# A change to a kernel

A Trainium2 kernel in Tile for eight cores. Each change is traced through the code before it is run; then its result is given, and at the end why.

## The inputs

From the reference program:

~~~python
kernel_name = 'mk_vit_tower_d1_tok_img768_r4_a41bc5'
~~~

The reference program's inputs, by name, type and shape, before any split over the cores:

~~~text
x: bfloat16 [16, 3, 96, 96]
L0_tok_conv_w: bfloat16 [192, 3, 16, 16]
L0_tok_conv_b: bfloat16 [192]
L0_tok_pos_table: bfloat16 [1024, 192]
L0_attn_w_in: bfloat16 [576, 192]
L0_attn_w_out: bfloat16 [192, 192]
L0_ffn_Wg: bfloat16 [128, 192]
L0_ffn_e_bias: bfloat16 [128]
L0_ffn_W_gate_up: bfloat16 [128, 192, 928]
L0_ffn_W_down: bfloat16 [128, 464, 192]
L0_ffn_Wsg: bfloat16 [192, 928]
L0_ffn_Wsu: bfloat16 [192, 928]
L0_ffn_Wsd: bfloat16 [928, 192]
~~~

## The kernel

This version passes the check below.

~~~python
import contextlib
import numpy as np
import ml_dtypes
import concourse.bass as bass
from concourse import mybir
F32 = mybir.dt.float32
BF = mybir.dt.bfloat16
HF = mybir.dt.float16
I16 = mybir.dt.int16
I32 = mybir.dt.int32
ALU = mybir.AluOpType
ACT = mybir.ActivationFunctionType
AX = mybir.AxisListType
ALL8 = ("core_a", "core_b", "hbm")
NT = 6
CH = 96
T = 72
TP = 80
def input_shard_spec():
    return {"x": (ALL8, None, None, None)}
def _consts():
    bf = ml_dtypes.bfloat16
    ca = np.eye(128, dtype=np.float32)
    cb = np.zeros((128, 632), np.float32)
    cb[:, 0:128] = np.triu(np.ones((128, 128)), 0)
    cb[:, 128:256] = 1.0
    for r in range(8):
        cb[r, 256 + 16 * r:256 + 16 * r + 16] = 1.0
    cb[:, 384:480] = np.arange(1, 97)[None, :]
    cb[:, 480] = np.arange(128)
    for h in range(6):
        cb[16 * h:16 * h + 16, 481 + h] = 1.0
    for img in range(2):
        for a in range(6):
            for b in range(6):
                row = (a % 3) * 27 + (b // 3) * 16 + (b % 3) * 5
                cb[row, 488 + 72 * (a // 3) + img * 36 + a * 6 + b] = 1.0
    cb[81, 488:560] = 1.0
    jt = np.zeros((8, 128, NT), np.float32)
    for p in range(8):
        jt[p] = (p + 1 + 8 * np.arange(NT))[None, :]
    return ca.astype(bf), cb.astype(bf), jt
def kernel(tc, ins, outs):
    nc = tc.nc
    ca_np, cb_np, jt_np = _consts()
    ca_d = nc.inline_tensor(ca_np, name="cst_a")
    cb_d = nc.inline_tensor(cb_np, name="cst_b")
    jt_d = nc.inline_tensor(jt_np, name="cst_j")
    V, S, P, G, Q = nc.vector, nc.scalar, nc.tensor, nc.gpsimd, nc.sync
    with contextlib.ExitStack() as es:
        sb = es.enter_context(tc.sbuf_pool(name="sb", bufs=1))
        ev1 = sb.tile([1, 8, 4], F32, name="ev1")
        ev2 = sb.tile([1, 8], F32, name="ev2")
        ev3 = sb.tile([1, 8, 8], F32, name="ev3")
        ev4 = sb.tile([1, 8], F32, name="ev4")
        ev5 = sb.tile([1, 8], F32, name="ev5")
        ev6 = sb.tile([96, 8, 12], F32, name="ev6")
        ev7 = sb.tile([96, 8, 4], F32, name="ev7")
        x2all = sb.tile([128, 5, 192], BF, name="x2all")
        wpall = sb.tile([128, 8, 82], BF, name="wpall")
        wwall = sb.tile([128, 8, 80], BF, name="wwall")
        rcv = sb.tile([TP, 8, 192], BF, name="rcv")
        fin = sb.tile([36, 8, 2, 192], BF, name="fin")
        x = ins["x"]
        ptab = ins["L0_tok_pos_table"]
        wgu_d, wd_d = ins["L0_ffn_W_gate_up"], ins["L0_ffn_W_down"]
        xs = sb.tile([96, 12, 96], BF, name="xs")
        def load_x(eng, b, c, sft):
            eng.dma_start(out=xs[32 * c + sft:32 * c + 32:2, 6 * b:6 * b + 6, 0:96 - 8 * sft],
                          in_=x[b, c].rearrange("(f k) w -> k f w", k=16)[:, :, 8 * sft:96])
        posA = sb.tile([82, 192], BF, name="posA")
        posB = sb.tile([81, 192], BF, name="posB")
        def load_pos(eng, k):
            src = ptab[k * 512:k * 512 + 480, :].rearrange("(l r) c -> l r c", r=160)[:, 0:27, :]
            eng.dma_start(out=(posB if k else posA)[0:81, :], in_=src)
        man = tc.manual_schedule(engines={mybir.EngineType.PE, mybir.EngineType.Activation, mybir.EngineType.DVE, mybir.EngineType.Pool})
        man.__enter__()
        dum = sb.tile([1, 4], F32, name="dum")
        V.memset(dum[:], 0.0)
        wz = sb.tile([128, 512], BF, name="wz")
        V.memset(wz[:], 0.0)
        cw = sb.tile([96, 2, 768], BF, name="cw")
        ca = sb.tile([128, 128], BF, name="ca")
        cb = sb.tile([128, 632], BF, name="cb")
        win = sb.tile([96, 6, 192], BF, name="win")
        wout = sb.tile([96, 2, 192], BF, name="wout")
        Q.dma_start(out=cw[:], in_=ins["L0_tok_conv_w"].rearrange("(t p) c k q -> p t (c k q)", p=96))
        S.dma_start(out=ca[:], in_=ca_d[:, :])
        load_x(G, 0, 0, 0)
        load_x(S, 0, 1, 0)
        S.activation(out=dum[0:1, 2:3], in_=dum[0:1, 3:4], func=ACT.Sqrt)
        Q.dma_start(out=win[:], in_=ins["L0_attn_w_in"].rearrange("(p t) c -> p t c", t=6))
        load_x(G, 0, 0, 1)
        load_x(Q, 0, 1, 1)
        load_x(G, 0, 2, 0)
        load_x(Q, 1, 1, 0)
        load_x(G, 0, 2, 1)
        load_x(Q, 1, 1, 1)
        load_x(G, 1, 0, 0)
        load_x(Q, 1, 2, 0)
        load_x(G, 1, 0, 1)
        load_x(G, 1, 2, 1)
        Q.dma_start(out=cb[:], in_=cb_d[:, :])
        load_pos(G, 0)
        load_pos(Q, 1)
        Q.dma_start(out=posA[81:82, :], in_=ins["L0_tok_conv_b"].rearrange("(o c) -> o c", o=1))
        Q.dma_start(out=wout[:], in_=ins["L0_attn_w_out"].rearrange("(p t) c -> p t c", t=2))
        wg = sb.tile([128, 192], BF, name="wg")
        Q.dma_start(out=wg[:], in_=ins["L0_ffn_Wg"][:, :])
        ebias = sb.tile([T, 128], BF, name="ebias")
        Q.dma_start(out=ebias[:], in_=ins["L0_ffn_e_bias"].rearrange("(o c) -> o c", o=1).broadcast_to([T, 128]))
        jcol = sb.tile([128, NT], F32, name="jcol")
        pid = Q.partition_id()
        Q.dma_start(out=jcol[:], in_=jt_d[bass.ds(pid, 1)].rearrange("o p j -> (o p) j"))
        wsg = sb.tile([96, 2, 928], BF, name="wsg")
        Q.dma_start(out=wsg[:], in_=ins["L0_ffn_Wsg"].rearrange("(k p) f -> p k f", k=2))
        wsu = sb.tile([96, 2, 928], BF, name="wsu")
        Q.dma_start(out=wsu[:], in_=ins["L0_ffn_Wsu"].rearrange("(k p) f -> p k f", k=2))
        wsd = sb.tile([116, 4, 384], BF, name="wsd")
        Q.dma_start(out=wsd[:], in_=ins["L0_ffn_Wsd"].rearrange("(a p b) f -> p a (b f)", a=4, b=2))
        cc = es.enter_context(tc.collective(
            replica_groups=[list(range(8))],
            shared_outs=[ev1[:], ev2[:], ev3[:], ev4[:], ev5[:], ev6[:], ev7[:], x2all[:], wpall[:], wwall[:], rcv[:], fin[:]], sems=12))
        sems = list(cc.sems)
        def xchg(k, out, in_, **kw):
            inc = cc.remote_dma_broadcast_einops(out, in_, remote_sem=sems[k], **kw)
            return lambda: cc.wait_inc(sems[k], inc, acquire=[out])
        idb = ca[:]
        tri = cb[:, 0:128]
        oneb = cb[:, 128:256]
        rind = cb[0:8, 256:384]
        slot = cb[:, 384:480]
        iotae = cb[:, 480:481]
        oha = cb[0:82, 488:560]
        ohb = cb[0:81, 560:632]
        onef = sb.tile([1, 128], F32, name="onef")
        V.memset(onef[:], 1.0 / 127.0)
        o127 = sb.tile([1, 128], F32, name="o127")
        V.memset(o127[:], 127.0)
        n1024 = sb.tile([128, 1], F32, name="n1024")
        V.memset(n1024[:], -1024.0)
        thr2 = sb.tile([128, 2], F32, name="thr2")
        V.memset(thr2[:, 0:1], 0.5)
        V.memset(thr2[:, 1:2], 96.5)
        eps5 = sb.tile([128, 1], F32, name="eps5")
        V.memset(eps5[:], 1e-5)
        vpad = sb.tile([96, 2, 2, 128], BF, name="vpad")
        V.memset(vpad[:], 0.0)
        apad = sb.tile([108, 4, 2, 64], BF, name="apad")
        V.memset(apad[:], 0.0)
        VM = sb.tile([128, 4, 384], BF, name="VM")
        V.memset(VM[:], 0.0)
        st1 = sb.tile([128, 4], F32, name="st1")
        V.memset(st1[:], 1e-8)
        st3 = sb.tile([128, 8], F32, name="st3")
        V.memset(st3[:], 3.0e38)
        x2b = sb.tile([TP, 192], BF, name="x2b")
        V.memset(x2b[:], 0.0)
        wp_ = sb.tile([128, 82], BF, name="wp_")
        V.memset(wp_[:], -1024.0)
        ww_ = sb.tile([128, 80], BF, name="ww_")
        V.memset(ww_[:], 0.0)
        oneT = sb.tile([128, T], F32, name="oneT")
        V.memset(oneT[:], 1.0)
        chs = sb.tile([T, 130], F32, name="chs")
        V.memset(chs[:], 3.0e38)
        idft = sb.tile([128, 128], F32, name="idft")
        G.tensor_copy(out=idft[:], in_=ca[:])
        idf = idft[:]
        hmt = sb.tile([96, 6], F32, name="hmt")
        G.tensor_copy(out=hmt[:], in_=cb[0:96, 481:487])
        with tc.psum_pool(name="psA", bufs=1) as ps:
            def ptile(shape, dt=F32, tag="tp", bufs=3):
                return ps.tile(shape, dt, tag=tag, bufs=bufs, name=tag)
            wps = ptile([128, 512], F32, "ht", 1)
            def heat(n, cols=256):
                for _ in range(n):
                    P.matmul(wps[:, 0:cols], lhsT=wz[:, 0:128], rhs=wz[:, 0:cols], start=True, stop=True)
            heat(7, 512)
            def colred(st, n, op, name):
                tp = ptile([n, 128], F32, "st", 2)
                P.transpose(tp[:], st, idf)
                r = sb.tile([n, 1], F32, name=name)
                V.tensor_reduce(out=r[:], in_=tp[:], op=op, axis=AX.X)
                return r
            def bcred(row, mul, f, op, name, n=8):
                o = ptile([128, n * f], F32, "st", 2)
                P.matmul(o[:], lhsT=mul[:], rhs=row, start=True, stop=True)
                g = sb.tile([128, f], F32, name=name)
                V.tensor_reduce(out=g[:], in_=o[:].rearrange("p (r f) -> p f r", r=n), op=op, axis=AX.X)
                return g
            def recip(a, n, name):
                r = sb.tile([128, n], F32, name=name)
                V.reciprocal(out=r[:], in_=a)
                return r
            cwp = sb.tile([96, 8, 2, 96], BF, name="cwp")
            cwv = cw[:].rearrange("p t (r m) -> p m t r", m=8)
            V.tensor_copy(out=cwp[:, 0:4], in_=cwv[:, 0:4])
            V.tensor_copy(out=cwp[:, 4:8], in_=cwv[:, 4:8])
            sw = sb.tile([128, 2], F32, name="sw")
            isw = sb.tile([128, 2], F32, name="isw")
            def wmax(i):
                tpw = ptile([1, 96], F32, "st", 2)
                P.transpose(tpw[:], wmx[:, i:i + 1], idf[0:96, 0:96])
                wm = sb.tile([1, 1], F32, name=f"wm{i}")
                V.tensor_reduce(out=wm[:], in_=tpw[:], op=ALU.max, axis=AX.X)
                return wm
            def wscale(i, wm):
                wb = ptile([128, 1], F32, "st", 2)
                P.matmul(wb[:], lhsT=onef[:], rhs=wm[:], start=True, stop=True)
                V.tensor_scalar(out=sw[:, i:i + 1], in0=wb[:], scalar1=1e-8 / 127.0, scalar2=None, op0=ALU.max)
                V.reciprocal(out=isw[:, i:i + 1], in_=sw[:, i:i + 1])
            wmx = sb.tile([96, 2], F32, name="wmx")
            V.tensor_reduce(out=wmx[:, 0:1], in_=win[:].rearrange("p a b -> p (a b)"), op=ALU.max, axis=AX.X, apply_absolute_value=True)
            cT = sb.tile([96, 8, 192], BF, name="cT")
            for g4 in range(2):
                tp = ptile([96, 4, 192], BF)
                for kk in range(4):
                    for t in range(2):
                        P.transpose(tp[:, kk, t * 96:t * 96 + 96], cwp[:, g4 * 4 + kk, t], idb[0:96, 0:96])
                (V.tensor_copy if g4 % 2 else S.copy)(out=cT[:, g4 * 4:g4 * 4 + 4, :], in_=tp[:])
            wraw = []
            for c in range(2):
                tp = ptile([96, 6, 96], BF)
                for t in range(6):
                    P.transpose(tp[:, t, :], win[:, t, c * 96:c * 96 + 96], idb[0:96, 0:96])
                wr = sb.tile([96, 576], BF, name=f"wraw{c}")
                S.copy(out=wr[:].rearrange("k (p t) -> k t p", t=6), in_=tp[:])
                wraw.append(wr)
                if c == 0:
                    wm0 = wmax(0)
            heat(2)
            wscale(0, wm0)
            heat(5)
            xsf = xs[:].rearrange("p r w -> p (r w)")
            hps = ptile([T, 192], F32, "mm", 2)
            for k in range(8):
                P.matmul(hps[:], lhsT=xsf[:, k::16], rhs=cT[:, k, :], start=(k == 0), stop=False)
            P.matmul(hps[:], lhsT=ohb, rhs=posB[:], start=False, stop=False)
            P.matmul(hps[:], lhsT=oha, rhs=posA[:], start=False, stop=True)
            wq = [sb.tile([96, 576], I16, name=f"wq{c}") for c in range(2)]
            wT = [sb.tile([96, 576], HF, name=f"wT{c}") for c in range(2)]
            V.tensor_scalar(out=wq[0][:], in0=wraw[0][:], scalar1=isw[0:96, 0:1], scalar2=None, op0=ALU.mult)
            S.activation(out=wq[1][:], in_=wraw[1][:], func=ACT.Copy, scale=isw[0:96, 0:1])
            V.tensor_copy(out=wT[0][:], in_=wq[0][:])
            V.tensor_scalar(out=st1[96:128, 0:3], in0=isw[96:128, 0:1].to_broadcast([32, 3]), scalar1=1e-8, scalar2=None, op0=ALU.mult)
            h0 = sb.tile([T, 192], F32, name="h0")
            st_ln = sb.tile([T, 6], F32, name="st_ln")
            mv_ln = sb.tile([T, 2], F32, name="mv_ln")
            V.bn_stats(out=st_ln[:], in_=hps[:])
            V.bn_aggr(out=mv_ln[:], in_=st_ln[:])
            sd_ln = sb.tile([T, 1], F32, name="sd_ln")
            S.activation(out=sd_ln[:], in_=mv_ln[:, 1:2], func=ACT.Sqrt, bias=eps5[0:T, :])
            xT = sb.tile([96, 2, T], F32, name="xT")
            xh = sb.tile([96, 2, T], HF, name="xh")
            xo = sb.tile([96, 2, T], HF, name="xo")
            heat(10)
            V.tensor_copy(out=wT[1][:], in_=wq[1][:])
            rs_ln = sb.tile([T, 1], F32, name="rs_ln")
            V.reciprocal(out=rs_ln[:], in_=sd_ln[:])
            xl = sb.tile([T, 192], F32, name="xl")
            V.tensor_scalar(out=xl[:], in0=hps[:], scalar1=mv_ln[:, 0:1], scalar2=rs_ln[:], op0=ALU.subtract, op1=ALU.mult)
            tpx = ptile([96, 2, T], F32)
            for c in range(2):
                P.transpose(tpx[:, c, :], xl[:, c * 96:c * 96 + 96], idf[0:T, 0:T])
            heat(2)
            V.tensor_copy(out=xh[:], in_=tpx[:])
            V.tensor_tensor(out=xo[:], in0=tpx[:], in1=xh[:], op=ALU.subtract)
            V.tensor_reduce(out=st1[0:96, 3:4], in_=tpx[:].rearrange("p a b -> p (a b)"), op=ALU.max, axis=AX.X, apply_absolute_value=True)
            S.copy(out=h0[:], in_=hps[:])
            S.copy(out=xT[:], in_=tpx[:])
            woq = sb.tile([96, 2, 2, 96], I16, name="woq")
            woT = sb.tile([96, 2, 192], BF, name="woT")
            qkq = ptile([96, 2, T], F32)
            qkk = ptile([96, 2, T], F32, "mm", 2)
            qkv = ptile([96, 2, T], F32, "mm", 2)
            for i, dst in enumerate((qkq, qkk, qkv)):
                for n, (c, xx) in enumerate(((0, xh), (1, xh), (0, xo), (1, xo))):
                    for t in range(2):
                        p0 = 96 * (2 * i + t)
                        P.matmul(dst[:, t, :], lhsT=wT[c][:, p0:p0 + 96], rhs=xx[:, c, :],
                                 start=(n == 0 and t == 0), stop=(n == 3), skip_group_check=True)
            tpo = ptile([96, 2, 2, 96], BF)
            for c in range(2):
                for t in range(2):
                    P.transpose(tpo[:, c, t, :], wout[:, t, c * 96:c * 96 + 96], idb[0:96, 0:96])
            S.activation(out=dum[0:1, 2:3], in_=sd_ln[0:1, 0:1], func=ACT.Exp, scale=0.0)
            wgT = sb.tile([96, 2, 128], F32, name="wgT")
            for i, dst in enumerate((qkq, qkk, qkv)):
                V.tensor_reduce(out=st1[0:96, i:i + 1], in_=dst[:].rearrange("p t n -> p (t n)"), op=ALU.max, axis=AX.X, apply_absolute_value=True)
            m1 = colred(st1[:], 4, ALU.max, "m1")
            e1 = ev1[:].rearrange("o r p -> o (r p)")
            w = xchg(0, e1, m1[:], repeat="R p f -> S f (R p)")
            V.tensor_reduce(out=wmx[:, 1:2], in_=wout[:].rearrange("p a b -> p (a b)"), op=ALU.max, axis=AX.X, apply_absolute_value=True)
            w4 = sb.tile([128, 1], F32, name="w4")
            V.tensor_scalar(out=w4[:], in0=sw[:, 0:1], scalar1=sw[:, 0:1], scalar2=0.25, op0=ALU.mult, op1=ALU.mult)
            r4 = recip(w4[:], 1, "r4")
            V.tensor_scalar(out=r4[:], in0=r4[:], scalar1=1e-8, scalar2=None, op0=ALU.mult)
            heat(9)
            w()
            g1 = bcred(e1, onef, 4, ALU.max, "g1")
            f1 = recip(g1[:], 4, "f1")
            tqs = [sb.tile([96, 2, T], I16, name=f"tq{i}") for i in range(3)]
            qm = sb.tile([96, 2, 2, 6, 36], BF, name="qm")
            tq0 = tqs[0][:].rearrange("p c (i n) -> p c i n", i=2)
            ki = sb.tile([96, 2, T], BF, name="ki")
            S.activation(out=tqs[1][:], in_=qkk[:], func=ACT.Copy, scale=f1[0:96, 1:2])
            V.tensor_scalar(out=tqs[0][:], in0=qkq[:], scalar1=f1[0:96, 0:1], scalar2=None, op0=ALU.mult)
            for h in range(3):
                V.tensor_scalar(out=qm[:, :, :, h, :], in0=tq0, scalar1=hmt[:, h:h + 1], scalar2=None, op0=ALU.mult)
            V.tensor_copy(out=ki[:], in_=tqs[1][:])
            S.activation(out=qm[:, :, :, 5, :], in_=tq0, func=ACT.Copy, scale=hmt[:, 5:6])
            for h in (3, 4):
                V.tensor_scalar(out=qm[:, :, :, h, :], in0=tq0, scalar1=hmt[:, h:h + 1], scalar2=None, op0=ALU.mult)
            S.activation(out=tqs[2][:], in_=qkv[:], func=ACT.Copy, scale=f1[0:96, 2:3])
            st2 = sb.tile([128, 1], F32, name="st2")
            V.tensor_scalar(out=st2[:], in0=f1[:, 0:1], scalar1=f1[:, 1:2], scalar2=r4[:], op0=ALU.mult, op1=ALU.mult)
            heat(12)
            sp = ptile([108, 8, 36], F32, "mm", 2)
            for t3 in range(2):
                for c in range(2):
                    for i in range(2):
                        P.matmul(sp[:, (c * 2 + i) * 2 + t3, :], lhsT=qm[:, c, i, 3 * t3:3 * t3 + 3, :].rearrange("p h n -> p (h n)"),
                                 rhs=ki[:, c, 36 * i:36 * i + 36], start=True, stop=True)
            V.tensor_reduce(out=st2[0:108, :], in_=sp[:].rearrange("p a b -> p (a b)"), op=ALU.max, axis=AX.X, apply_absolute_value=True)
            heat(3)
            m2 = colred(st2[:], 1, ALU.max, "m2")
            w = xchg(1, ev2[:], m2[:], repeat="R p f -> S p (R f)")
            for d in range(2):
                V.tensor_copy(out=vpad[:, :, :, 64 * d:64 * d + 36], in_=tqs[2][:].rearrange("p c (i n) -> p c i n", i=2))
            rowm = sb.tile([108, 8], F32, name="rowm")
            V.tensor_reduce(out=rowm[:], in_=sp[:], op=ALU.max, axis=AX.X)
            sqk = sb.tile([128, 1], F32, name="sqk")
            V.tensor_scalar(out=sqk[:], in0=g1[:, 0:1], scalar1=g1[:, 1:2], scalar2=w4[:], op0=ALU.mult, op1=ALU.mult)
            heat(3)
            vt = ptile([128, 4, 96], F32, "mm", 2)
            for c in range(2):
                for i in range(2):
                    P.matmul(vt[:, c * 2 + i, :], lhsT=vpad[:, c, i, :], rhs=idb[0:96, 0:96], start=True, stop=True)
            S.copy(out=VM[0:36, :, 0:336].rearrange("p b (i s) -> p b i s", s=112)[:, :, :, 0:16],
                   in_=vt[0:36, :, 0:48].rearrange("p b (i d) -> p b i d", d=16))
            S.copy(out=VM[64:100, :, 48:384].rearrange("p b (i s) -> p b i s", s=112)[:, :, :, 0:16],
                   in_=vt[64:100, :, 48:96].rearrange("p b (i d) -> p b i d", d=16))
            wm1 = wmax(1)
            heat(1)
            w()
            g2 = bcred(ev2[:], onef, 1, ALU.max, "g2")
            f2 = recip(g2[:], 1, "f2")
            ss = sb.tile([128, 1], F32, name="ss")
            S1 = sb.tile([108, 8, 36], I16, name="S1")
            Ex = sb.tile([108, 8, 36], F32, name="Ex")
            rmx = sb.tile([108, 8], I16, name="rmx")
            H = [slice(0, 4), slice(4, 8)]
            V.tensor_scalar(out=rmx[:], in0=rowm[:], scalar1=f2[0:108, :], scalar2=None, op0=ALU.mult)
            V.tensor_scalar(out=S1[:, H[0]], in0=sp[:, H[0]], scalar1=f2[0:108, :], scalar2=None, op0=ALU.mult)
            V.tensor_scalar(out=ss[:], in0=g2[:], scalar1=sqk[:], scalar2=None, op0=ALU.mult)
            V.tensor_tensor(out=S1[:, H[0]], in0=S1[:, H[0]], in1=rmx[:, H[0]].unsqueeze(2).to_broadcast([108, 4, 36]), op=ALU.subtract)
            S.activation(out=Ex[:, H[0]], in_=S1[:, H[0]], func=ACT.Exp, scale=ss[0:108, :])
            V.tensor_scalar(out=S1[:, H[1]], in0=sp[:, H[1]], scalar1=f2[0:108, :], scalar2=None, op0=ALU.mult)
            V.tensor_tensor(out=S1[:, H[1]], in0=S1[:, H[1]], in1=rmx[:, H[1]].unsqueeze(2).to_broadcast([108, 4, 36]), op=ALU.subtract)
            S.activation(out=Ex[:, H[1]], in_=S1[:, H[1]], func=ACT.Exp, scale=ss[0:108, :])
            heat(16)
            for hf in H:
                V.tensor_reduce(out=st3[0:108, hf], in_=Ex[:, hf], op=ALU.add, axis=AX.X)
            m3 = colred(st3[:], 8, ALU.min, "m3")
            heat(5)
            e3 = ev3[:].rearrange("o r p -> o (r p)")
            w = xchg(2, e3, m3[:], repeat="R p f -> S f (R p)")
            rs = sb.tile([108, 8], F32, name="rs")
            V.reciprocal(out=rs[:], in_=st3[0:108, :])
            V.tensor_tensor(out=Ex[:], in0=Ex[:], in1=rs[:].unsqueeze(2).to_broadcast([108, 8, 36]), op=ALU.mult)
            wscale(1, wm1)
            s1v = sb.tile([128, 1], F32, name="s1v")
            V.tensor_scalar(out=s1v[:], in0=g1[:, 2:3], scalar1=sw[:, 0:1], scalar2=None, op0=ALU.mult)
            rv8 = recip(s1v[:], 1, "rv8")
            V.tensor_scalar(out=rv8[:], in0=rv8[:], scalar1=1e-8, scalar2=None, op0=ALU.mult)
            heat(4)
            w()
            f3 = bcred(e3, o127, 1, ALU.min, "f3", 64)
            tp = ptile([128, 4, 108], BF)
            aT = sb.tile([128, 4, 108], BF, name="aT")
            st4 = sb.tile([128, 1], F32, name="st4")
            heat(5)
            for q2 in range(2):
                V.tensor_scalar(out=apad[:, 2 * q2:2 * q2 + 2, :, 0:36], in0=Ex[:, 4 * q2:4 * q2 + 4].rearrange("p (b t) k -> p b t k", t=2),
                                scalar1=f3[0:108, :], scalar2=128.0, op0=ALU.mult, op1=ALU.add)
                for b in (2 * q2, 2 * q2 + 1):
                    P.transpose(tp[:, b, :], apad[:, b].rearrange("p t k -> p (t k)"), idb[0:108, 0:108])
            V.tensor_scalar(out=st4[:], in0=f3[:], scalar1=rv8[:], scalar2=None, op0=ALU.mult)
            V.tensor_scalar(out=aT[:], in0=tp[:], scalar1=-128.0, scalar2=None, op0=ALU.add)
            heat(4)
            cp = ptile([96, 2, T], F32, "mm", 2)
            for c in range(2):
                for i in range(2):
                    for h in range(3):
                        P.matmul(cp[:, c, 36 * i:36 * i + 36], lhsT=VM[:, c * 2 + i, h * 96:h * 96 + 96],
                                 rhs=aT[:, c * 2 + i, h * 36:h * 36 + 36], start=(h == 0), stop=(h == 2))
            V.tensor_reduce(out=st4[0:96, :], in_=cp[:].rearrange("p a b -> p (a b)"), op=ALU.max, axis=AX.X, apply_absolute_value=True)
            heat(4)
            m4 = colred(st4[:], 1, ALU.max, "m4")
            w = xchg(3, ev4[:], m4[:], repeat="R p f -> S p (R f)")
            V.tensor_scalar(out=woq[:], in0=tpo[:], scalar1=isw[0:96, 1:2], scalar2=None, op0=ALU.mult)
            V.tensor_copy(out=woT[:].rearrange("k c (p t) -> k c t p", t=2), in_=woq[:])
            sa = recip(f3[:], 1, "sa")
            sav = sb.tile([128, 1], F32, name="sav")
            V.tensor_scalar(out=sav[:], in0=sa[:], scalar1=s1v[:], scalar2=sw[:, 1:2], op0=ALU.mult, op1=ALU.mult)
            rav = recip(sav[:], 1, "rav")
            V.tensor_scalar(out=rav[:], in0=rav[:], scalar1=1e-8, scalar2=None, op0=ALU.mult)
            heat(10)
            w()
            g4 = bcred(ev4[:], onef, 1, ALU.max, "g4")
            f4 = recip(g4[:], 1, "f4")
            ct = sb.tile([96, 2, T], I16, name="ct")
            V.tensor_scalar(out=ct[:], in0=cp[:], scalar1=f4[0:96, :], scalar2=None, op0=ALU.mult)
            ci = sb.tile([96, 2, T], BF, name="ci")
            V.tensor_copy(out=ci[:], in_=ct[:])
            st5 = sb.tile([128, 1], F32, name="st5")
            V.tensor_scalar(out=st5[:], in0=f4[:], scalar1=rav[:], scalar2=None, op0=ALU.mult)
            S.activation(out=dum[0:1, 0:1], in_=f4[0:1, :], func=ACT.Sqrt)
            heat(9)
            yp = ptile([96, 2, T], F32, "mm", 2)
            for t in range(2):
                for c in range(2):
                    P.matmul(yp[:, t, :], lhsT=woT[:, c, t * 96:t * 96 + 96], rhs=ci[:, c, :], start=(c == 0), stop=(c == 1))
            V.tensor_reduce(out=st5[0:96, :], in_=yp[:].rearrange("p a b -> p (a b)"), op=ALU.max, axis=AX.X, apply_absolute_value=True)
            heat(4)
            m5 = colred(st5[:], 1, ALU.max, "m5")
            w = xchg(4, ev5[:], m5[:], repeat="R p f -> S p (R f)")
            sco = sb.tile([128, 1], F32, name="sco")
            V.tensor_scalar(out=sco[:], in0=g4[:], scalar1=sav[:], scalar2=None, op0=ALU.mult)
            xq = sb.tile([96, 2, T], F32, name="xq")
            xqh = sb.tile([96, 2, T], I16, name="xqh")
            V.tensor_scalar(out=xqh[:], in0=xT[:], scalar1=f1[0:96, 3:4], scalar2=None, op0=ALU.mult)
            V.tensor_scalar(out=xq[:], in0=xqh[:], scalar1=g1[0:96, 3:4], scalar2=None, op0=ALU.mult)
            wgm = sb.tile([128, 6], F32, name="wgm")
            V.bn_stats(out=wgm[:], in_=wg[:])
            wgv = sb.tile([128, 2], F32, name="wgv")
            V.bn_aggr(out=wgv[:], in_=wgm[:])
            wgc = sb.tile([128, 192], F32, name="wgc")
            V.tensor_scalar(out=wgc[:], in0=wg[:], scalar1=wgv[:, 0:1], scalar2=None, op0=ALU.subtract)
            heat(10)
            w()
            g5 = bcred(ev5[:], onef, 1, ALU.max, "g5")
            f5 = recip(g5[:], 1, "f5")
            sy = sb.tile([128, 1], F32, name="sy")
            r = sb.tile([96, 2, T], F32, name="r")
            yq = sb.tile([96, 2, T], I16, name="yq")
            V.tensor_scalar(out=yq[:], in0=yp[:], scalar1=f5[0:96, :], scalar2=None, op0=ALU.mult)
            V.tensor_scalar(out=sy[:], in0=g5[:], scalar1=sco[:], scalar2=None, op0=ALU.mult)
            V.tensor_scalar(out=r[:], in0=yq[:], scalar1=sy[0:96, :], scalar2=None, op0=ALU.mult)
            V.tensor_tensor(out=r[:], in0=r[:], in1=xq[:], op=ALU.add)
            tpg = ptile([96, 2, 128], F32)
            for k in range(2):
                P.transpose(tpg[:, k, :], wgc[:, 96 * k:96 * k + 96], idf)
            S.copy(out=wgT[:], in_=tpg[:])
            st6 = sb.tile([96, 12], F32, name="st6")
            for c in range(2):
                V.bn_stats(out=st6[:, 6 * c:6 * c + 6], in_=r[:, c, :])
            w = xchg(5, ev6[:], st6[:], repeat="R p f -> S p R f")
            st7 = sb.tile([96, 4], F32, name="st7")
            V.tensor_reduce(out=st7[:, 0:2], in_=r[:], op=ALU.max, axis=AX.X)
            V.tensor_reduce(out=st7[:, 2:4], in_=r[:], op=ALU.min, axis=AX.X)
            w7 = xchg(11, ev7[:], st7[:], repeat="R p f -> S p R f")
            w()
            mv = sb.tile([96, 2, 2], F32, name="mv")
            for c in range(2):
                V.bn_aggr(out=mv[:, c, :], in_=ev6[:, :, 6 * c:6 * c + 6])
            rs6 = sb.tile([96, 2], F32, name="rs6")
            sd6 = sb.tile([96, 2], F32, name="sd6")
            S.activation(out=sd6[:], in_=mv[:, :, 1], func=ACT.Sqrt, bias=eps5[0:96, :])
            w7()
            gx = sb.tile([96, 2], F32, name="gx")
            V.tensor_reduce(out=gx[:], in_=ev7[:, :, 0:2].rearrange("p r f -> p f r"), op=ALU.max, axis=AX.X)
            gn = sb.tile([96, 2], F32, name="gn")
            V.tensor_reduce(out=gn[:], in_=ev7[:, :, 2:4].rearrange("p r f -> p f r"), op=ALU.min, axis=AX.X)
            V.tensor_tensor(out=gx[:], in0=gx[:], in1=mv[:, :, 0], op=ALU.subtract)
            V.tensor_tensor(out=gn[:], in0=mv[:, :, 0], in1=gn[:], op=ALU.subtract)
            V.tensor_tensor(out=gx[:], in0=gx[:], in1=gn[:], op=ALU.max)
            V.reciprocal(out=rs6[:], in_=sd6[:])
            gs = sb.tile([96, 2], F32, name="gs")
            V.tensor_tensor(out=gs[:], in0=gx[:], in1=rs6[:], op=ALU.mult)
            heat(24)
            tp7 = ptile([1, 2, 96], F32, "st", 2)
            for c in range(2):
                P.transpose(tp7[:, c, :], gs[:, c:c + 1], idf[0:96, 0:96])
            rn = sb.tile([96, 2, T], F32, name="rn")
            V.tensor_scalar(out=rn[:, 0], in0=r[:, 0], scalar1=mv[:, 0, 0:1], scalar2=rs6[:, 0:1], op0=ALU.subtract, op1=ALU.mult)
            m7 = sb.tile([1, 1], F32, name="m7")
            V.tensor_reduce(out=m7[:], in_=tp7[:].rearrange("o c p -> o (c p)"), op=ALU.max, axis=AX.X)
            heat(3)
            b7 = ptile([128, 1], F32, "st", 2)
            P.matmul(b7[:], lhsT=onef[:], rhs=m7[:], start=True, stop=True)
            V.tensor_scalar(out=rn[:, 1], in0=r[:, 1], scalar1=mv[:, 1, 0:1], scalar2=rs6[:, 1:2], op0=ALU.subtract, op1=ALU.mult)
            heat(8)
            s7 = sb.tile([128, 1], F32, name="s7")
            V.tensor_scalar(out=s7[:], in0=b7[:], scalar1=1e-8 / 127.0, scalar2=None, op0=ALU.max)
            f7 = recip(s7[:], 1, "f7")
            rnh = sb.tile([96, 2, T], I16, name="rnh")
            V.tensor_scalar(out=rnh[:], in0=rn[:], scalar1=f7[0:96, :], scalar2=None, op0=ALU.mult)
            rq = sb.tile([96, 2, T], BF, name="rq")
            V.tensor_copy(out=rq[:], in_=rnh[:])
            hp = ptile([T, 192], F32, "mm", 2)
            for c in range(2):
                P.matmul(hp[:, 96 * c:96 * c + 96], lhsT=rq[:, c, :], rhs=idb[0:96, 0:96], start=True, stop=True)
            h1 = sb.tile([T, 192], F32, name="h1")
            V.scalar_tensor_tensor(out=h1[:], in0=hp[:], scalar=s7[0:T, :], in1=h0[:], op0=ALU.mult, op1=ALU.add)
            heat(3)
            tph = ptile([96, 2, T], F32)
            for k in range(2):
                P.transpose(tph[:, k, :], h1[:, 96 * k:96 * k + 96], idf[0:T, 0:T])
            st_l2 = sb.tile([T, 6], F32, name="st_l2")
            V.bn_stats(out=st_l2[:], in_=h1[:])
            mv_l2 = sb.tile([T, 2], F32, name="mv_l2")
            V.bn_aggr(out=mv_l2[:], in_=st_l2[:])
            sd_l2 = sb.tile([T, 1], F32, name="sd_l2")
            S.activation(out=sd_l2[:], in_=mv_l2[:, 1:2], func=ACT.Sqrt, bias=eps5[0:T, :])
            S.activation(out=dum[0:1, 0:1], in_=sd_l2[0:1, :], func=ACT.Sigmoid)
            h1T = sb.tile([96, 2, T], F32, name="h1T")
            V.tensor_copy(out=h1T[:], in_=tph[:])
            rs_l2 = sb.tile([T, 1], F32, name="rs_l2")
            V.reciprocal(out=rs_l2[:], in_=sd_l2[:])
            heat(5)
            lp = ptile([T, 128], F32, "mm", 2)
            for k in range(2):
                P.matmul(lp[:], lhsT=h1T[:, k, :], rhs=wgT[:, k, :], start=(k == 0), stop=(k == 1))
            V.tensor_scalar(out=x2b[0:T, :], in0=h1[:], scalar1=mv_l2[:, 0:1], scalar2=rs_l2[:], op0=ALU.subtract, op1=ALU.mult)
            heat(3)
            wx2 = xchg(6, x2all[:], x2b[:], repeat="R (t q) c -> S (R q) t c", sizes={"q": 16})
            tp = ptile([96, 2, T], BF)
            for k in range(2):
                P.transpose(tp[:, k, :], x2b[0:T, 96 * k:96 * k + 96], idb[0:T, 0:T])
            sig = sb.tile([T, 128], F32, name="sig")
            S.activation(out=sig[:], in_=lp[:], func=ACT.Sigmoid, scale=rs_l2[:])
            x2Tb = sb.tile([96, 2, T], BF, name="x2Tb")
            S.copy(out=x2Tb[:], in_=tp[:])
            heat(8)
            sint = sb.tile([116, 8, T], BF, name="sint")
            sgp, sup = [None, None], [None, None]
            def sh_gu(hf):
                gp = ptile([116, 4, CH], F32)
                up = ptile([116, 4, CH], F32)
                for w_, dst in ((wsg, gp), (wsu, up)):
                    for m in range(4):
                        st = (2 * hf + m // 2) * 232 + m % 2
                        for k in range(2):
                            P.matmul(dst[:, m, 0:T], lhsT=w_[:, k, st:st + 231:2], rhs=x2Tb[:, k, :], start=(k == 0), stop=(k == 1))
                sgp[hf], sup[hf] = gp, up
            def sh_act(hf):
                sg = sb.tile([116, 4, T], BF, name=f"ssg{hf}")
                S.activation(out=sg[:], in_=sgp[hf][:, :, 0:T], func=ACT.Silu)
                return sg
            S.activation(out=dum[0:1, 1:2], in_=sig[0:1, 0:1], func=ACT.Silu)
            V.tensor_tensor(out=chs[:, 0:128], in0=sig[:], in1=ebias[:], op=ALU.add)
            mx8 = sb.tile([T, 8], F32, name="mx8")
            V.max(out=mx8[:], in_=chs[:])
            rep = sb.tile([T, 130], F32, name="rep")
            V.match_replace(out=rep[:], in_to_replace=mx8[:], in_values=chs[:], imm_value=-3.0e38)
            msk = sb.tile([T, 128], BF, name="msk")
            V.tensor_tensor(out=msk[:], in0=rep[:, 0:128], in1=chs[:, 0:128], op=ALU.not_equal)
            sh_gu(0)
            tpm = ptile([128, T], BF, "st", 2)
            P.transpose(tpm[:], msk[:], idb[0:T, 0:T])
            big = sb.tile([128, T], F32, name="big")
            S.activation(out=big[:], in_=tpm[:], func=ACT.Identity, scale=1100.0, bias=n1024[:])
            cs = sb.tile([128, T], F32, name="cs")
            V.tensor_tensor_scan(out=cs[:], data0=oneT[:], data1=tpm[:], initial=0.0, op0=ALU.mult, op1=ALU.add)
            V.tensor_tensor(out=wp_[:, 0:T], in0=cs[:], in1=big[:], op=ALU.min)
            G.tensor_copy(out=wp_[:, 80:81], in_=cs[:, T - 1:T])
            wpo = xchg(7, wpall[:], wp_[:], repeat="R p f -> S p R f")
            sg0 = sh_act(0)
            wsel = sb.tile([T, 128], F32, name="wsel")
            wsum = sb.tile([T, 1], F32, name="wsum")
            V.scalar_tensor_tensor(out=wsel[:], in0=sig[:], scalar=1.0, in1=msk[:], op0=ALU.mult, op1=ALU.mult, accum_out=wsum[:])
            V.tensor_scalar(out=wsum[:], in0=wsum[:], scalar1=1e-20, scalar2=None, op0=ALU.add)
            V.reciprocal(out=wsum[:], in_=wsum[:])
            wselb = sb.tile([T, 128], BF, name="wselb")
            V.tensor_scalar(out=wselb[:], in0=wsel[:], scalar1=wsum[:], scalar2=2.5, op0=ALU.mult, op1=ALU.mult)
            heat(4)
            sh_gu(1)
            heat(4)
            tpw = ptile([128, T], BF, "st", 2)
            P.transpose(tpw[:], wselb[:], idb[0:T, 0:T])
            sg1 = sh_act(1)
            S.copy(out=ww_[:, 0:T], in_=tpw[:])
            www = xchg(8, wwall[:], ww_[:], repeat="R p f -> S p R f")
            V.tensor_tensor(out=sint[:, 0:4, :], in0=sup[0][:, :, 0:T], in1=sg0[:], op=ALU.mult)
            V.tensor_tensor(out=sint[:, 4:8, :], in0=sup[1][:, :, 0:T], in1=sg1[:], op=ALU.mult)
            hsh = sb.tile([T, 192], F32, name="hsh")
            wpo()
            cnt = wpall[:, :, 80]
            tot = sb.tile([128, 1], F32, name="tot")
            V.tensor_reduce(out=tot[:], in_=cnt, op=ALU.add, axis=AX.X)
            ab = sb.tile([128, 2], BF, name="ab")
            V.tensor_tensor(out=ab[:], in0=tot[:].to_broadcast([128, 2]), in1=thr2[:], op=ALU.is_gt)
            heat(7)
            ip = ptile([128, 2], F32, "st", 2)
            P.matmul(ip[:], lhsT=tri, rhs=ab[:], start=True, stop=False, skip_group_check=True)
            P.matmul(ip[:, 1:2], lhsT=oneb, rhs=ab[:, 0:1], start=False, stop=True, skip_group_check=True)
            ntp = ptile([1, 2], F32, "st", 2)
            P.matmul(ntp[:], lhsT=oneb[:, 0:1], rhs=ab[:], start=True, stop=True)
            inc = sb.tile([128, 8], F32, name="inc")
            V.tensor_tensor_scan(out=inc[:], data0=oneT[:, 0:8], data1=cnt, initial=0.0, op0=ALU.mult, op1=ALU.add)
            idx = sb.tile([128, 2], F32, name="idx")
            V.tensor_tensor(out=idx[:], in0=ip[:], in1=ab[:], op=ALU.mult)
            ysh = ptile([T, 192], F32, "mm", 2)
            def ysh_mm(ms):
                for m in ms:
                    P.matmul(ysh[:], lhsT=sint[:, m, :], rhs=wsd[:, m // 2, 192 * (m % 2):192 * (m % 2) + 192], start=(m == 0), stop=(m == 7))
            ysh_mm(range(3))
            sel = sb.tile([128, 2, NT], BF, name="sel")
            V.tensor_tensor(out=sel[:], in0=jcol[:].unsqueeze(1).to_broadcast([128, 2, NT]), in1=idx[:].unsqueeze(2).to_broadcast([128, 2, NT]), op=ALU.is_equal)
            ep = ptile([1, NT], F32, "st", 2)
            P.matmul(ep[:], lhsT=iotae, rhs=sel[:, 0, :], start=True, stop=False)
            P.matmul(ep[:], lhsT=iotae, rhs=sel[:, 1, :], start=False, stop=True)
            off = sb.tile([128, 8], BF, name="off")
            V.tensor_tensor(out=off[:], in0=inc[:], in1=cnt, op=ALU.subtract)
            s2 = sb.tile([128, 2, NT], BF, name="s2")
            V.tensor_tensor(out=s2[:, 0, :], in0=sel[:, 0, :], in1=sel[:, 1, :], op=ALU.add)
            V.tensor_scalar(out=s2[:, 1, :], in0=sel[:, 1, :], scalar1=-96.0, scalar2=None, op0=ALU.mult)
            ei = sb.tile([1, NT], I32, name="ei")
            V.tensor_copy(out=ei[:], in_=ep[:])
            wgu, wdn = [], []
            for j in range(NT):
                a = sb.tile([96, 2, 928], BF, name=f"wgu{j}")
                b = sb.tile([116, 2, 384], BF, name=f"wdn{j}")
                e = Q.value_load(ei[0:1, j:j + 1], min_val=0, max_val=127)
                for f0, f1_ in ((0, 464), (464, 928)) if j == 0 else ((0, 928),):
                    Q.dma_start(out=a[:, :, f0:f1_], in_=wgu_d[bass.ds(e, 1)].rearrange("o (k p) f -> p (o k) f", k=2)[:, :, f0:f1_])
                Q.dma_start(out=b[:], in_=wd_d[bass.ds(e, 1)].rearrange("o (a p b) f -> p (o a) (b f)", a=2, b=2))
                wgu.append(a)
                wdn.append(b)
            wmr0 = sb.tile([128, 5, 8, 16], BF, name="wmr0")
            S.copy(out=wmr0[:], in_=wpall[:, :, 0:80].rearrange("p r (t q) -> p t r q", q=16))
            heat(2)
            op_ = ptile([8, NT], F32, "st", 2)
            P.matmul(op_[:], lhsT=off[:], rhs=s2[:, 0, :], start=True, stop=False)
            P.matmul(op_[:], lhsT=oneb[:, 0:8], rhs=s2[:, 1, :], start=False, stop=True)
            offs = sb.tile([8, NT], BF, name="offs")
            V.tensor_copy(out=offs[:], in_=op_[:])
            pcp = ptile([128, 5, NT], F32, "st", 2)
            pc = sb.tile([128, 5, NT], F32, name="pc")
            pw = sb.tile([128, 5, NT], F32, name="pw")
            for t in range(5):
                P.matmul(pcp[:, t, :], lhsT=wmr0[:, t].rearrange("p r q -> p (r q)"), rhs=s2[:, 0, :], start=(t == 0), stop=False, skip_group_check=True)
            for t in range(5):
                P.matmul(pcp[:, t, :], lhsT=rind, rhs=offs[:], start=False, stop=True, skip_group_check=True)
            ysh_mm(range(3, 8))
            heat(2)
            V.tensor_copy(out=pc[:], in_=pcp[:])
            st_ = {}
            def mk_O(j):
                O = sb.tile([128, 5, CH], BF, name=f"O{j}")
                if j == 0:
                    for t in range(5):
                        V.tensor_scalar(out=O[:, t, :], in0=slot, scalar1=pc[:, t, j:j + 1], scalar2=None, op0=ALU.is_equal)
                else:
                    V.tensor_tensor(out=O[:], in0=slot.unsqueeze(1).to_broadcast([128, 5, CH]),
                                    in1=pc[:, :, j:j + 1].to_broadcast([128, 5, CH]), op=ALU.is_equal)
                st_[j] = {"O": O}
            def mk_D(j):
                D = sb.tile([128, 5, 128], BF, name=f"D{j}")
                V.tensor_tensor(out=D[:], in0=idb.unsqueeze(1).to_broadcast([128, 5, 128]),
                                in1=pw[:, :, j:j + 1].to_broadcast([128, 5, 128]), op=ALU.mult)
                st_[j]["D"] = D
            mk_O(0)
            nti = sb.tile([1, 2], F32, name="nti")
            V.tensor_copy(out=nti[:], in_=ntp[:])
            nt_i = sb.tile([1, 1], I32, name="nt_i")
            V.tensor_tensor(out=nt_i[:], in0=nti[:, 0:1], in1=nti[:, 1:2], op=ALU.add)
            www()
            wmr1 = sb.tile([128, 5, 8, 16], BF, name="wmr1")
            S.copy(out=wmr1[:], in_=wwall[:].rearrange("p r (t q) -> p t r q", q=16))
            pcw = ptile([128, 5, NT], F32, "st", 2)
            for t in range(5):
                P.matmul(pcw[:, t, :], lhsT=wmr1[:, t].rearrange("p r q -> p (r q)"), rhs=s2[:, 0, :], start=True, stop=True)
            heat(2)
            V.tensor_copy(out=pw[:], in_=pcw[:])
            V.tensor_tensor(out=hsh[:], in0=ysh[:], in1=h1[:], op=ALU.add)
            wx2()
        with tc.psum_pool(name="psB", bufs=1) as ps:
            def ptile(shape, dt, tag, bufs=1):
                return ps.tile(shape, dt, tag=tag, bufs=bufs, name=tag)
            acc = [ptile([128, 512], F32, f"acc{i}") for i in range(2)]
            def gather(j):
                O = st_[j]["O"]
                xg = ptile([96, 192], F32, "xg")
                for t in range(5):
                    for k in range(2):
                        P.matmul(xg[:, 96 * k:96 * k + 96], lhsT=x2all[:, t, 96 * k:96 * k + 96], rhs=O[:, t, :], start=(t == 0 and k == 0), stop=(t == 4),
                                 skip_group_check=True)
                xgs = sb.tile([96, 2, CH], BF, name=f"xgs{j}")
                V.tensor_copy(out=xgs[:].rearrange("p a b -> p (a b)"), in_=xg[:])
                st_[j].update(xgs=xgs)
            def transp(j):
                O, D = st_[j]["O"], st_[j]["D"]
                OT = sb.tile([CH, 5, 128], BF, name=f"OT{j}")
                ota = ptile([CH, 512], F32, "ot")
                for t in range(4):
                    P.matmul(ota[:, 128 * t:128 * t + 128], lhsT=O[:, t, :], rhs=D[:, t, :], start=(t == 0), stop=True, skip_group_check=True)
                otb = ptile([CH, 128], F32, "xg")
                P.matmul(otb[:], lhsT=O[:, 4, :], rhs=D[:, 4, :], start=True, stop=True)
                S.copy(out=OT[:, 0:4, :].rearrange("p a b -> p (a b)"), in_=ota[:])
                S.copy(out=OT[:, 4, :], in_=otb[:])
                st_[j]["OT"] = OT
            def gateup(j):
                xgs = st_[j]["xgs"]
                gp = ptile([116, 4, CH], F32, "g")
                up = ptile([116, 4, CH], F32, "u")
                for gi, dst in ((0, gp), (1, up)):
                    for m in range(4):
                        st = gi * 464 + (m // 2) * 232 + m % 2
                        for k in range(2):
                            P.matmul(dst[:, m, :], lhsT=wgu[j][:, k, st:st + 231:2], rhs=xgs[:, k, :], start=(k == 0), stop=(k == 1))
                sg = sb.tile([116, 4, CH], BF, name=f"sg{j}")
                S.activation(out=sg[:], in_=gp[:], func=ACT.Silu)
                it = sb.tile([116, 4, CH], BF, name=f"it{j}")
                V.tensor_tensor(out=it[:], in0=up[:], in1=sg[:], op=ALU.mult)
                st_[j]["it"] = it
            def down(j):
                it = st_[j]["it"]
                yp = ptile([CH, 200], F32, "y", 2)
                for m in range(4):
                    P.matmul(yp[:, 0:192], lhsT=it[:, m, :], rhs=wdn[j][:, m // 2, 192 * (m % 2):192 * (m % 2) + 192], start=(m == 0), stop=(m == 3))
                ys = sb.tile([CH, 192], BF, name=f"ys{j}")
                S.copy(out=ys[:], in_=yp[:, 0:192])
                st_[j]["ys"] = ys
            def combine(j):
                OT, ys = st_[j]["OT"], st_[j]["ys"]
                for t, b, o, c0, c1 in ((0, 0, 0, 0, 192), (1, 0, 192, 0, 192), (4, 0, 384, 0, 128), (2, 1, 0, 0, 192), (3, 1, 192, 0, 192), (4, 1, 384, 128, 192)):
                    P.matmul(acc[b][:, o:o + c1 - c0], lhsT=OT[:, t, :], rhs=ys[:, c0:c1], start=(j == 0 and o == 0), stop=True,
                             skip_group_check=True)
            NS = NT - 1
            gather(0)
            mk_D(0)
            transp(0)
            mk_O(1)
            for j in range(NS):
                gateup(j)
                if j:
                    combine(j - 1)
                if j + 1 < NS:
                    gather(j + 1)
                    mk_D(j + 1)
                down(j)
                if j + 1 < NS:
                    transp(j + 1)
                if j + 2 < NT:
                    mk_O(j + 2)
            mk_D(NS)
            combine(NS - 1)
            man.__exit__(None, None, None)
            nreg = nc.values_load(nt_i[0:1, 0:1], min_val=0, max_val=256)
            with tc.If(nreg > 8 * NS):
                j = NS
                gather(j)
                transp(j)
                gateup(j)
                down(j)
                combine(j)
            part = sb.tile([128, 5, 192], BF, name="part")
            V.tensor_copy(out=part[:, 0:2, :].rearrange("p a b -> p (a b)"), in_=acc[0][:, 0:384])
            S.copy(out=part[:, 2:4, :].rearrange("p a b -> p (a b)"), in_=acc[1][:, 0:384])
            V.tensor_copy(out=part[:, 4, 0:128], in_=acc[0][:, 384:512])
            S.copy(out=part[:, 4, 128:192], in_=acc[1][:, 384:448])
            w = xchg(9, rcv[:], part[:], rearrange="R (S q) t c -> S (t q) R c", sizes={"q": 16})
            hps = ptile([128, 512], F32, "ot")
            for _ in range(10):
                P.matmul(hps[:, 0:256], lhsT=wz[:, 0:128], rhs=wz[:, 0:256], start=True, stop=True)
            w()
            fp = ptile([TP, 192], F32, "xg")
            for r_ in range(8):
                P.matmul(fp[:], lhsT=idb[0:TP, 0:TP], rhs=rcv[:, r_, :], start=(r_ == 0), stop=(r_ == 7))
            ob = sb.tile([T, 192], BF, name="ob")
            V.tensor_tensor(out=ob[:], in0=fp[0:T, :], in1=hsh[:], op=ALU.add)
            w = xchg(10, fin[:], ob[:], repeat="R (p e) f -> S p R e f", sizes={"e": 2})
            w()
        Q.dma_start(out=outs[0].rearrange("b t f -> (b t) f").rearrange("(r p e) f -> p r (e f)", r=8, e=2),
                    in_=fin[:].rearrange("p r e f -> p r (e f)"))
~~~

## The check

Each version is built for the chip and then run in the instruction-level simulator with its race detector on. The run must end, and the outputs must be finite and agree with the reference within bounds. A version can fail by a data race, a semaphore race, a deadlock, NaN or inf, wrong values, a read of memory that it has not written, or a refusal by the build. The simulator fills memory that was never written with NaN and refuses most reads of bytes that still belong to an earlier tile. Tile gives a tile its slot at its first write; tiles of one tag take their slots in the order in which the code first writes them, while other ready work may be reordered; a deadlock over slots is found when the kernel is built. The race detector takes semaphore waits and drains, with what follows from them, as order. Queue order serves between TensorE's matmuls and transposes, except in the row-tile case below; on another engine it does not order a compute instruction's write after an earlier compute instruction's read, whatever the distance. It also counts as data races, when nothing orders them, two engines on one PSUM bank and 32-partition quadrant, reads included; two matmuls from different row tiles of one tiling mode into one bank and quadrant; and two Pool instructions in which different Q7 cores both read or both write the same 16 partitions, the cores being counted from each operand's start partition. A wait on an engine's compute instruction covers its earlier compute instructions. Most reads of SBUF or PSUM bytes last written under another tensor's name are refused, padding included.

## Change 1, to the kernel above

~~~diff
--- before.py
+++ after.py
@@ -619,6 +619,10 @@
             V.tensor_scalar(out=s2[:, 1, :], in0=sel[:, 1, :], scalar1=-96.0, scalar2=None, op0=ALU.mult)
             ei = sb.tile([1, NT], I32, name="ei")
             V.tensor_copy(out=ei[:], in_=ep[:])
+            nti = sb.tile([1, 2], F32, name="nti")
+            V.tensor_copy(out=nti[:], in_=ntp[:])
+            nt_i = sb.tile([1, 1], I32, name="nt_i")
+            V.tensor_tensor(out=nt_i[:], in0=nti[:, 0:1], in1=nti[:, 1:2], op=ALU.add)
             wgu, wdn = [], []
             for j in range(NT):
                 a = sb.tile([96, 2, 928], BF, name=f"wgu{j}")
@@ -632,6 +636,9 @@
             wmr0 = sb.tile([128, 5, 8, 16], BF, name="wmr0")
             S.copy(out=wmr0[:], in_=wpall[:, :, 0:80].rearrange("p r (t q) -> p t r q", q=16))
             heat(2)
+            www()
+            wmr1 = sb.tile([128, 5, 8, 16], BF, name="wmr1")
+            S.copy(out=wmr1[:], in_=wwall[:].rearrange("p r (t q) -> p t r q", q=16))
             op_ = ptile([8, NT], F32, "st", 2)
             P.matmul(op_[:], lhsT=off[:], rhs=s2[:, 0, :], start=True, stop=False)
             P.matmul(op_[:], lhsT=oneb[:, 0:8], rhs=s2[:, 1, :], start=False, stop=True)
@@ -642,10 +649,12 @@
             pw = sb.tile([128, 5, NT], F32, name="pw")
             for t in range(5):
                 P.matmul(pcp[:, t, :], lhsT=wmr0[:, t].rearrange("p r q -> p (r q)"), rhs=s2[:, 0, :], start=(t == 0), stop=False, skip_group_check=True)
+            pcw = ptile([128, 5, NT], F32, "st", 2)
+            for t in range(5):
+                P.matmul(pcw[:, t, :], lhsT=wmr1[:, t].rearrange("p r q -> p (r q)"), rhs=s2[:, 0, :], start=True, stop=True)
             for t in range(5):
                 P.matmul(pcp[:, t, :], lhsT=rind, rhs=offs[:], start=False, stop=True, skip_group_check=True)
             ysh_mm(range(3, 8))
-            heat(2)
             V.tensor_copy(out=pc[:], in_=pcp[:])
             st_ = {}
             def mk_O(j):
@@ -663,27 +672,10 @@
                                 in1=pw[:, :, j:j + 1].to_broadcast([128, 5, 128]), op=ALU.mult)
                 st_[j]["D"] = D
             mk_O(0)
-            nti = sb.tile([1, 2], F32, name="nti")
-            V.tensor_copy(out=nti[:], in_=ntp[:])
-            nt_i = sb.tile([1, 1], I32, name="nt_i")
-            V.tensor_tensor(out=nt_i[:], in0=nti[:, 0:1], in1=nti[:, 1:2], op=ALU.add)
-            www()
-            wmr1 = sb.tile([128, 5, 8, 16], BF, name="wmr1")
-            S.copy(out=wmr1[:], in_=wwall[:].rearrange("p r (t q) -> p t r q", q=16))
-            pcw = ptile([128, 5, NT], F32, "st", 2)
-            for t in range(5):
-                P.matmul(pcw[:, t, :], lhsT=wmr1[:, t].rearrange("p r q -> p (r q)"), rhs=s2[:, 0, :], start=True, stop=True)
-            heat(2)
-            V.tensor_copy(out=pw[:], in_=pcw[:])
-            V.tensor_tensor(out=hsh[:], in0=ysh[:], in1=h1[:], op=ALU.add)
             wx2()
-        with tc.psum_pool(name="psB", bufs=1) as ps:
-            def ptile(shape, dt, tag, bufs=1):
-                return ps.tile(shape, dt, tag=tag, bufs=bufs, name=tag)
-            acc = [ptile([128, 512], F32, f"acc{i}") for i in range(2)]
-            def gather(j):
+            g0p = ptile([96, 192], F32)
+            def gather_mm(j, xg):
                 O = st_[j]["O"]
-                xg = ptile([96, 192], F32, "xg")
                 for t in range(5):
                     for k in range(2):
                         P.matmul(xg[:, 96 * k:96 * k + 96], lhsT=x2all[:, t, 96 * k:96 * k + 96], rhs=O[:, t, :], start=(t == 0 and k == 0), stop=(t == 4),
@@ -691,6 +683,17 @@
                 xgs = sb.tile([96, 2, CH], BF, name=f"xgs{j}")
                 V.tensor_copy(out=xgs[:].rearrange("p a b -> p (a b)"), in_=xg[:])
                 st_[j].update(xgs=xgs)
+            heat(1)
+            V.tensor_tensor(out=hsh[:], in0=ysh[:], in1=h1[:], op=ALU.add)
+            V.tensor_copy(out=pw[:], in_=pcw[:])
+            gather_mm(0, g0p)
+            heat(7)
+        with tc.psum_pool(name="psB", bufs=1) as ps:
+            def ptile(shape, dt, tag, bufs=1):
+                return ps.tile(shape, dt, tag=tag, bufs=bufs, name=tag)
+            acc = [ptile([128, 512], F32, f"acc{i}") for i in range(2)]
+            def gather(j):
+                gather_mm(j, ptile([96, 192], F32, "xg"))
             def transp(j):
                 O, D = st_[j]["O"], st_[j]["D"]
                 OT = sb.tile([CH, 5, 128], BF, name=f"OT{j}")
@@ -730,23 +733,19 @@
                     P.matmul(acc[b][:, o:o + c1 - c0], lhsT=OT[:, t, :], rhs=ys[:, c0:c1], start=(j == 0 and o == 0), stop=True,
                              skip_group_check=True)
             NS = NT - 1
-            gather(0)
+            mk_O(1)
             mk_D(0)
-            transp(0)
-            mk_O(1)
             for j in range(NS):
                 gateup(j)
                 if j:
                     combine(j - 1)
                 if j + 1 < NS:
                     gather(j + 1)
-                    mk_D(j + 1)
+                transp(j)
                 down(j)
-                if j + 1 < NS:
-                    transp(j + 1)
+                mk_D(j + 1)
                 if j + 2 < NT:
                     mk_O(j + 2)
-            mk_D(NS)
             combine(NS - 1)
             man.__exit__(None, None, None)
             nreg = nc.values_load(nt_i[0:1, 0:1], min_val=0, max_val=256)
~~~

### Trace

1. The hunks in the diff's order.
 a. `nti` and `nt_i` move up to just after `ei`; they read PSUM tile `ntp` (tag "st", 2 slots).
 b. `www()` and the `wmr1` copy move up to just after `wmr0` and `heat(2)`; they touch semaphore 8, `wwall` and the ScalarE queue.
 c. `pcw` (tag "st") and its five matmuls move between the two `pcp` loops; one `heat(2)` goes.
 d. The old block is removed; `g0p` (tag "tp" of psA) is added, and `gather_mm` is split from `gather`.
 e. The order becomes `heat(1)`, `hsh`, the `pw` copy, `gather_mm(0, g0p)`, `heat(7)`, all inside psA.
 f. In psB, `gather(j)` passes an "xg" tile to `gather_mm`.
 g. The expert loop is reordered: `mk_O(1)`, `mk_D(0)` first; `transp(j)` after `gather(j+1)`; `mk_D(j+1)` unconditional; `mk_D(NS)` after the loop removed.

2. Tag "st" by hand. The tiles in first-write order are `ip`, `ntp`, `ep`, `op_`, `pcp`, `pcw`. `ip` takes one slot and `ntp` the other. `idx` reads `ip`, so `ep` can take its slot. The VectorE copies `ei` and `nti` read `ep` and `ntp` before `op_` is written, so `op_` finds a released slot and `pcp` can take the other. That leaves `pcw`.

3. Does `pcw` wait for something that is behind it? Its slot must come from `op_`, since `pcp` stays live until the `pc` copy. The last reader of `op_` is `V.tensor_copy(out=offs[:], in_=op_[:])`, which the code writes before the first `pcp` matmul. On TensorE the order is `op_`, `pcp` (5), `pcw` (5), `pcp` (5). The `offs` copy needs only the `op_` matmuls, which are earlier in that order. No cycle forms. Were the slots taken strictly in turn, `op_` would go to `ntp`'s slot, which `nti` has released, `pcp` to `ep`'s, and `pcw` to `op_`'s: the same answer.

4. Accumulation across the interleaving. `pcp` opens with `start=(t == 0)` and the second loop adds with `start=False`. Each `pcw` matmul has `start=True`. The Trainium skill's PSUM page says such a matmul clears the written bits only over its own 2 KiB bank and the quadrants it writes. `pcw` is live together with `pcp`, and two live tiles never share a bank, so the bits of `pcp` survive. Within `pcw` the five outputs are separate 6-column slices and none is accumulated, so clearing bits there loses no data.

5. The moved wait `www()`. Its increments come from `xchg(8, ...)`, issued after `S.copy(out=ww_[:, 0:T], ...)`, well before on every core. Could the earlier wait hold back a sender that another core needs? Exchanges 6, 7 and 8 are all issued before `wpo()`, and the next exchange is 9, at the end. The order of waits stays `wpo`, `www`, `wx2`, each on its own semaphore. `wmr1` reads `wwall` after `www()`, whose `acquire=[out]` names it. On ScalarE the only earlier neighbour is `wmr0`, which does not depend on `wmr1`.

6. `gather_mm(0, g0p)` in psA. `ptile([96, 192], F32)` defaults to tag "tp" with 3 slots; 768 bytes fit one bank. Its predecessors under that tag are the `x2b` transpose tile, read by `x2Tb`, and the `gp` and `up` pairs, read by `ssg0`, `ssg1` and the two `sint` multiplies. All these reads are in the code before `g0p`. It reads `x2all` after `wx2()` and `O0` after `mk_O(0)`. The name `st_` is bound earlier. `x2all` is written over 128 partitions by the exchange, the x2b padding rows being memset.

7. Does any VectorE reader meet TensorE in a bank? `hsh` reads `ysh` (tag "mm") after `ysh_mm(range(3, 8))`; later matmuls go to the "ht", "tp" and, in psB, other tiles. `pw` reads `pcw` after its matmuls, and `xgs0` reads `g0p` after the ten gather matmuls, while `heat(7)` writes only `wps`. psB tiles reuse these banks, and their first writes depend on the releases of the old tiles, among them `g0p`, whose reader is the `xgs0` copy. psB itself has acc0, acc1, xg, ot, g, u and y twice: eight banks.

8. The loop, NS = 5. Before it: `O0`, `xgs0`, `O1`, `D0`.
 - j=0: `gateup(0)` uses `xgs0`; `gather(1)` uses `O1`; `transp(0)` uses `D0`; `down(0)`; `mk_D(1)` finds `st_[1]`; `mk_O(2)`.
 - j=2: `gateup(2)`, `combine(1)` with `OT1` and `ys1`, `gather(3)` with `O3` from j=1, `transp(2)` with `D2` from j=1, `down(2)`, `mk_D(3)`, `mk_O(4)`.
 - j=4: `gateup(4)` with `xgs4` from j=3, `combine(3)`, no gather, `transp(4)`, `down(4)`, `mk_D(5)` with `O5` from j=3.
 - After: `combine(4)`. The If block then has `O5` and `D5`.
 So does `mk_O` wipe an entry that already holds `D` or `xgs`? Each index is set once, before its updates.

9. Tag "xg" has one slot, and its order is now `gather(j+1)`, then `otb` of `transp(j)`. `otb` waits for the VectorE copy of `xgs(j+1)`, which stands behind `it(j)` there. `it(j)` waits for ScalarE `sg(j)`, which needs only gate matmuls issued earlier. On ScalarE `OT(j)` precedes `ys(j)`, and `down(j)` follows `transp(j)` on TensorE; these agree. `gather(j+2)` waits for the `otb` copy, already ahead. "ot" waits for the previous `OT` copy; "g" and "u" for `sg(j)` and `it(j)`. No ring closes.

10. `acc` keeps `start=(j == 0 and o == 0)`, and `combine(0)` still comes first in each bank; the six outputs use disjoint columns. `nt_i` is written before `values_load`, with the same sum.

11. Weighing: no step ends in a fault. The riskiest new access is the TensorE write of `pcw` into the slot that `op_` held; the `offs` copy, written ahead of it, closes it. The `otb` write into "xg" comes next, closed by the `xgs` copy. The forecast is a pass, with some doubt left over the tightened slot reuse.

Verdict before the run: it passes the check (chance of passing: 88 in 100).

### Result

The version passed the check.

## Why change 1 passed

A near version deadlocked:

~~~text
concourse.bass_interp.DeadlockException: Deadlock detected!
Tile st_1009 (needed by I-1010, InstMatmult from kernel.py::650) is waiting for a slot of tag 'st' (without tag= or offset=, a tile's tag is its name) of pool 'psA' (bufs=2); all of that tag's slots are held by st_1001, st_888.
If the tiles on a line above must be live at the same time, raise bufs= for their tag or give some of them another tag.
Core 0, ins I-1011, InstMatmult from kernel.py::650 deadlocked waiting for instruction I-1010, InstMatmult from kernel.py::650 to start in instruction I-1011
[cut]
~~~

From that version to this one:

~~~diff
--- before.py
+++ after.py
@@ -620,4 +620,8 @@
             ei = sb.tile([1, NT], I32, name="ei")
             V.tensor_copy(out=ei[:], in_=ep[:])
+            nti = sb.tile([1, 2], F32, name="nti")
+            V.tensor_copy(out=nti[:], in_=ntp[:])
+            nt_i = sb.tile([1, 1], I32, name="nt_i")
+            V.tensor_tensor(out=nt_i[:], in0=nti[:, 0:1], in1=nti[:, 1:2], op=ALU.add)
             wgu, wdn = [], []
             for j in range(NT):
@@ -685,8 +689,4 @@
             gather_mm(0, g0p)
             heat(7)
-            nti = sb.tile([1, 2], F32, name="nti")
-            V.tensor_copy(out=nti[:], in_=ntp[:])
-            nt_i = sb.tile([1, 1], I32, name="nt_i")
-            V.tensor_tensor(out=nt_i[:], in0=nti[:, 0:1], in1=nti[:, 1:2], op=ALU.add)
         with tc.psum_pool(name="psB", bufs=1) as ps:
             def ptile(shape, dt, tag, bufs=1):
~~~

The tightest place is tag "st" of `psA`, two slots, where `pcw` is now first written between the two `pcp` loops while `pcp` is live. `pcp` is freed only by `V.tensor_copy(out=pc[:], in_=pcp[:])`, behind the second `pcp` loop on TensorE, so `pcw` needs the other slot. `V.tensor_copy(out=nti[:], in_=ntp[:])`, now right after the `ei` copy, frees `ntp` early. `ep` and `ntp` are then released, `op_` and `pcp` take those slots, and the `offs` copy releases `op_` for `pcw`.

In the near version the `nti` copy stands after `gather_mm(0, g0p)` and `heat(7)`. `ntp` then holds its slot; `ep`, `op_` and `pcp` pass through the other one. `pcw` needs either slot, and neither can come free before it is written: the reader of `ntp` is behind the `pw` copy that reads `pcw`, and the closing matmuls of `pcp` are behind `pcw`. The message says a tile of tag 'st' waits while `st_1001` and `st_888` hold both slots; its line 650, counted from the hunk headers, is the `pcw` matmul, and the only other tiles of the tag with accesses still to come there are `pcp` and `ntp`.

In the original kernel `pcw` came after both the `pc` and `nti` copies. That a slot comes free only after its tile's last access is how Tile releases a tile; the message itself says only that all of the tag's slots are held.

On a chip. No chip run of this version is shown, and a pass in the simulator leaves that open.

The trace in hindsight. The forecast was right, and step 2 decided it: "VectorE copies `ei` and `nti` read `ep` and `ntp` before `op_` is written". The recount agrees: `psB` fills eight banks; `g0p` has 768 bytes; NS is 5 and `D5` is made at j=4. Step 11 credits only the `offs` copy; the near version keeps that copy and still deadlocks, so the moved `nti` copy is equally needed. Step 5 needed less: `www()` itself holds no engine; later accesses of `wwall` wait. The result settles the doubt about slot reuse in "st" and "xg" for the build.

To carry over. When a matmul into a tagged PSUM tile is moved earlier, list the tag's live tiles at its first write and check that the last access of each tile whose slot is needed stands before it in the code.
